# A change to a kernel

A Trainium2 kernel in raw Bass. Each change is traced through the code before it is run; then its result is given, and at the end why.

## The inputs

From the reference program:

~~~python
kernel_name = 'mk_seq_preln_d1_jaxref_r8_f59ed2'
_drawn_inputs = setup_inputs
def setup_inputs(seed: int=0):
    np.random.seed(seed)
    _w = jnp.asarray
    def _L0_attn_setup():
        import jax, jax.numpy as jnp
        import numpy as np
        NUM_HEADS = 16
        def _stablemax3_s(x):
            pos = 1.0 + x * (1.0 + 0.5 * x * (1.0 + x / 3.0))
            neg = 1.0 / (1.0 - x * (1.0 - 0.5 * x * (1.0 - x / 3.0)))
            return jnp.where(x >= 0, pos, neg)
        def stablemax3(logits, axis=-1):
            logits = logits - jnp.max(logits, axis=axis, keepdims=True)
            s = _stablemax3_s(logits)
            return s / jnp.sum(s, axis=axis, keepdims=True)
        key = jax.random.key(seed)
        k1, k2, k3 = jax.random.split(key, 3)
        B, S, D = (2, 256, 128)
        x = jax.random.normal(k1, (B, S, D), dtype=jnp.float32)
        w_qkv = jax.random.normal(k2, (3 * D, D), dtype=jnp.float32) * 0.02
        w_out = jax.random.normal(k3, (D, D), dtype=jnp.float32) * 0.02
        b_out = jnp.zeros((D,), dtype=jnp.float32)
        return {'x': x, 'w_qkv': w_qkv, 'w_out': w_out, 'b_out': b_out}
    _L0_attn_in = _L0_attn_setup()
    def _L0_ffn_setup():
        import jax, jax.numpy as jnp
        import numpy as np
        B, S, D, F, E, K = (4, 256, 128, 512, 4, 2)
        key = jax.random.key(seed)
        k = jax.random.split(key, 6)
        x = jax.random.normal(k[0], (B, S, D), jnp.float32)
        router_w = jax.random.normal(k[1], (D, E), jnp.float32) * D ** (-0.5)
        router_b = jnp.zeros((E,), jnp.float32)
        w1 = jax.random.normal(k[2], (E, D, F), jnp.float32) * 0.02
        w3 = jax.random.normal(k[3], (E, D, F), jnp.float32) * 0.02
        w2 = jax.random.normal(k[4], (E, F, D), jnp.float32) * 0.02
        return {'x': x, 'router_w': router_w, 'router_b': router_b, 'w1': w1, 'w3': w3, 'w2': w2}
    _L0_ffn_in = _L0_ffn_setup()
    _d = {'L0_attn_x': _L0_attn_in['x'], 'L0_attn_w_qkv': _L0_attn_in['w_qkv'], 'L0_attn_w_out': _L0_attn_in['w_out'], 'L0_attn_b_out': _L0_attn_in['b_out'], 'L0_ffn_router_w': _L0_ffn_in['router_w'], 'L0_ffn_router_b': _L0_ffn_in['router_b'], 'L0_ffn_w1': _L0_ffn_in['w1'], 'L0_ffn_w3': _L0_ffn_in['w3'], 'L0_ffn_w2': _L0_ffn_in['w2']}
    _x0 = _d['L0_attn_x']
    _d['L0_attn_x'] = jax.random.normal(jax.random.fold_in(jax.random.key(seed), 1), (32, 256, 128), dtype=_x0.dtype)
    del _x0
    return _d
def setup_inputs(seed=0):
    import zlib
    import numpy as np
    out = dict(_drawn_inputs(seed))
    spreads = {'L0_attn_b_out': (0.0, 0.1), 'L0_ffn_router_b': (0.0, 0.8)}
    factors = {'L0_attn_w_qkv': 8.0,
     'L0_attn_w_out': 8.0,
     'L0_ffn_router_w': 8.0,
     'L0_ffn_w1': 6.373,
     'L0_ffn_w3': 6.343,
     'L0_ffn_w2': 6.352}
    for name, (base, spread) in spreads.items():
        noise = np.random.default_rng([zlib.crc32(name.encode()), seed]).standard_normal(out[name].shape)
        drawn = base * np.exp(spread * noise) if base else spread * noise
        out[name] = jnp.asarray(drawn.astype(out[name].dtype))
    for name, factor in factors.items():
        out[name] = (out[name] * factor).astype(out[name].dtype)
    return out
~~~

## The kernel

This version passes the check below. Parts that the changes do not touch are left out, as marked.

~~~python
from contextlib import ExitStack
import numpy as np
import concourse.bass as bass
from concourse import mybir
P = 128
S = 256
D = 128
H = 16
NG = 4
E = 4
F = 512
TS = 256
PR = D + 2
F32 = mybir.dt.float32
F32R = mybir.dt.float32r
U32 = mybir.dt.uint32
I32 = mybir.dt.int32
ALU = mybir.AluOpType
ACT = mybir.ActivationFunctionType
AX = mybir.AxisListType
ROOT = 0.596071637983322
SQB = -1.5 * ROOT
QC = 2.0 / ROOT - ROOT * ROOT / 4.0
BIG23 = 8388608.0
def sizes(NB):
    return NB * S + TS, 2 * NB * S // TS + E - 1
def row_constants(NB):
    reg, nt = sizes(NB)
    parts = {
        "eoff": np.tile(np.arange(E) * reg, 4),
        "kval": np.repeat([0, 1], 16),
        "eval": np.tile(np.arange(E), 4),
# ... lines 33 to 36 left out
        "t4": np.repeat(np.arange(nt), E),
        "t256": TS * np.arange(nt),
    }
    at, n = {}, 0
# ... lines 41 to 44 left out
class Queues:
    def __init__(self, new_sem, rings):
        self.new_sem = new_sem
        self.rings = rings
        self.sems = {}
        self.value = {}
        self.count = {}
        self.q = {e: [] for e in ("sp", "pe", "act", "dve", "pool")}
    def sem_of(self, key):
        name = key[0]
        if name in self.rings:
            name = f"{name}_{key[1] % self.rings[name]}"
        if name not in self.sems:
            self.sems[name] = self.new_sem(f"s_{name}")
            self.count[name] = 0
        return name
    def put(self, eng, key, waits, fn, inc=1):
        sem = None
        if key is not None:
            sem = self.sem_of(key)
            self.count[sem] += inc
            assert key not in self.value, key
            self.value[key] = (sem, self.count[sem])
        self.q[eng].append((waits, fn, sem, inc))
    def dma(self, eng, key, waits, fn):
        self.put(eng, key, waits, fn, 16)
    def emit(self, name, eng):
# ... lines 72 to 98 left out
):
    NB = x.shape[0]
    SCALE = float(D // H) ** -0.5
    with ExitStack() as ctx:
        def sb(name, cols, dt=F32, rows=P):
            return ctx.enter_context(nc.sbuf_tensor(name, [rows, cols], dt))
        def sem(name):
            return ctx.enter_context(nc.semaphore(name))
        psum = ctx.enter_context(nc.psum_tensor("ps", [P, 4096], F32))
        UNIT = [psum[:, 1024 * i:1024 * (i + 1)] for i in range(3)]
        PO = psum[:, 3072:3584]
        PM = psum[:, 3584:4096]
        scr = nc.dram_tensor("scr_qk", [4, 2, P, 3 * S], F32, kind="Internal").ap()
        REG, NT = sizes(NB)
        NTOK = NB * S
        NP = NB // 2
        CROW, _ = row_constants(NB)
        slots = nc.dram_tensor("slots", [E * REG + TS, PR], F32, kind="Internal").ap()
        wscr = nc.dram_tensor("wscr", [E * P, 5 * F], F32, kind="Internal").ap()
        x1d = nc.dram_tensor("x1d", [NB, S, D], F32, kind="Internal").ap()
        zd = nc.dram_tensor("zd", [2 * NTOK, D], F32, kind="Internal").ap()
        scm = nc.dram_tensor("scr_m", [4, 2 * H, S], F32, kind="Internal").ap()
# ... lines 121 to 123 left out
        def cc(name):
            o, n = CROW[name]
            return crow[:, o:o + n]
# ... lines 127 to 132 left out
        X = [sb(f"X{i}", S) for i in range(8)]
        XN = [sb(f"XN{i}", S) for i in range(2)]
        XT = [sb(f"XT{i}", S) for i in range(4)]
        ST = [sb(f"ST{i}", 12) for i in range(2)]
        MV = [sb(f"MV{i}", 4) for i in range(2)]
        LR = [sb(f"LR{i}", 8) for i in range(2)]
        cst = sb("cst", 2)
        HL = [sb(f"HL{i}", 4 * S, F32R) for i in range(2)]
        KS = [sb(f"KS{i}", NG * S, F32R) for i in range(3)]
        QS = [sb(f"QS{i}", H * S, F32R) for i in range(3)]
        MN = [sb(f"MN{i}", 2 * H) for i in range(2)]
        MW = [sb(f"MW{i}", 2 * H) for i in range(2)]
        MH = [sb(f"MH{i}", 4 * H, F32R) for i in range(2)]
        MR = [sb(f"MR{i}", S, F32R, 2 * H) for i in range(2)]
        VA = [sb(f"VA{i}", 4 * 384) for i in range(2)]
        SQ = [sb(f"SQ{i}", 1024) for i in range(2)]
        T = [sb(f"T{i}", 2048) for i in range(4)]
        OS = [sb(f"OS{i}", 512) for i in range(2)]
        RC = [sb(f"RC{i}", 32) for i in range(2)]
        AT = [sb(f"AT{i}", S) for i in range(2)]
        ATT = [sb(f"ATT{i}", S) for i in range(2)]
        PL = [sb(f"PL{i}", 4 * PR) for i in range(2)]
        ST2 = [sb(f"ST2{i}", 12) for i in range(2)]
        MV2 = [sb(f"MV2{i}", 4) for i in range(2)]
        LR2 = [sb(f"LR2{i}", 8) for i in range(2)]
        X2T = [sb(f"X2T{i}", S) for i in range(2)]
        LG, RK, PS = sb("LG", 16), sb("RK", 16), sb("PS", 16)
        GT, EQ = sb("GT", 64), sb("EQ", 64)
        OH = [sb(f"OH{i}", 32) for i in range(2)]
        SEL = [sb(f"SEL{i}", 16) for i in range(2)]
        AC = sb("AC", 4 * (2 * NB + 1))
        TP, PT = sb("TP", 32), sb("PT", 32)
        LK, GE = sb("LK", 8), sb("GE", 12)
        GA = sb("GA", 4 * NB)
        IX = [sb(f"IX{i}", 8, U32) for i in range(2)]
        CN, DN, CU, DV = sb("CN", E), sb("DN", 5), sb("CU", 5), sb("DV", 4)
        FA, FL, CT, DC, VV = sb("FA", 4), sb("FL", 4), sb("CT", 20), sb("DC", 5), sb("VV", 5)
        GEQ, GP = sb("GEQ", 4 * NT), sb("GP", 4 * NT)
        BT, BU, EF = sb("BT", NT), sb("BU", NT), sb("EF", NT)
        TB = sb("TB", 2 * NT, I32)
        PX = sb("PX", 8, U32)
        PAD = sb("PAD", PR)
        WB = [sb(f"WB{i}", 5 * F, F32R) for i in range(2)]
        XG = [sb(f"XG{i}", 2 * PR) for i in range(3)]
        XH = [sb(f"XH{i}", TS, F32R) for i in range(2)]
        XL = [sb(f"XL{i}", TS, F32R) for i in range(2)]
        SI = [sb(f"SI{i}", 512) for i in range(2)]
        HH = [sb(f"HH{i}", 4 * TS) for i in range(2)]
        Y = [sb(f"Y{i}", TS) for i in range(2)]
        ZI = [sb(f"ZI{i}", 2, U32) for i in range(2)]
        Q = Queues(sem, {
            "x": 8, "qkw": 4, "kqd": 3, "kq": 3, "mrw": 4, "mrr": 4, "x1s": 8, "sc": 3, "wt": 2, "xg": 3, "z": 2,
            "fz": 3, "fx": 3, "out": 3})
        put, dma = Q.put, Q.dma
        def load(key, dst, src):
            dma("sp", key, [], lambda e: e.dma_start(dst, src))
        load(("sqs",), sqs[:, :], squares)
        load(("crow",), crow[:, :], rows[0].partition_broadcast(P))
        load(("rw",), rw[:, :], r_w)
        load(("rb",), rb[:, :], r_b.partition_broadcast(P))
        load(("wqk",), wqk[:, :], w_qk)
        load(("wv",), wv[:, :], w_v)
        load(("wo",), wo[:, :], w_o)
        load(("bo",), bo[:, :], b_o.partition_broadcast(P))
        put("dve", ("cst",), [], lambda e: [e.memset(cst[:, 0:1], -0.5), e.memset(cst[:, 1:2], -0.5)][-1])
        put("dve", ("wqs",), [("wqk",)],
            lambda e: e.tensor_scalar(wqk[:, D:], wqk[:, D:], -SCALE, None, ALU.mult))
        for i in range(3):
            put("pool", ("qzero", i), [], lambda e, i=i: e.memset(QS[i][:, :].bitcast(F32), 0.0))
            put("dve", ("kone", i), [], lambda e, i=i: e.memset(KS[i][96:P, :].bitcast(F32), 1.0))
        for i in range(2):
            put("dve", ("vzero", i), [], lambda e, i=i: e.memset(VA[i][:, :], 0.0))
            put("dve", ("vone", i), [("vzero", i)], lambda e, i=i: e.memset(
                VA[i][:, :].rearrange("p (a m c) -> p a m c", a=4, c=48)[:, :, :, 8:9], 1.0))
        Q.q["act"].append(([], lambda e: e.preload_act_table_set("natural_log_exp_and_others"), None, 0))
        def load_x(b):
            dma("sp", ("x", b), [("x1s", b - 8), ("xn2", b - 8, 1)] if b >= 8 else [], lambda e: e.dma_start(
                X[b % 8][:, :].rearrange("p (t d) -> p t d", t=2), x[b].rearrange("(t p) d -> p t d", p=P)))
        def ln_stats(b):
            st, mv, X_ = ST[b % 2], MV[b % 2], X[b % 8]
            for t in range(2):
                put("dve", ("lst", b, t), [("x", b)],
                    lambda e, t=t: e.bn_stats(st[:, 6 * t:6 * t + 6], X_[:, D * t:D * t + D]))
            for t in range(2):
                put("dve", ("lag", b, t), [("lst", b, t), ("lrs", b - 2) if b >= 2 else None],
                    lambda e, t=t: e.bn_aggr(mv[:, 2 * t:2 * t + 2], st[:, 6 * t:6 * t + 6]))
        def ln_norm(b):
# ... lines 220 to 231 left out
            put("pool", ("xb", b), [("bo",), ("xn", b, 1)],
                lambda e: e.tensor_tensor(X_[:, :].rearrange("p (t d) -> p t d", t=2),
                                          X_[:, :].rearrange("p (t d) -> p t d", t=2),
                                          bo[:, :].unsqueeze(1).to_broadcast([P, 2, D]), ALU.add))
        misc_free = [None]
        def qk(b):
            xt, hl = XT[b % 4], HL[b % 2]
            hlf = hl[:, :].bitcast(F32)
            def pe(e):
                e.matmul(PM[:, 0:S], wqk[:, 0:D], xt[:, :], start=True, stop=True)
                return e.matmul(PM[:, S:2 * S], wqk[:, D:], xt[:, :], start=True, stop=True)
            put("pe", ("qkp", b), [("xT", b), ("wqs",), misc_free[0]], pe)
            put("act", ("hi", b), [("qkp", b), ("qkw", b - 2) if b >= 2 else None],
                lambda e: e.copy(hl[:, S:3 * S], PM[:, :]))
            put("dve", ("lo", b), [("hi", b)],
                lambda e: e.tensor_tensor(
                    bass.AP(hl[:, :].tensor, 0, [[4 * S, P], [3 * S, 2], [1, S]]),
                    PM[:, :].rearrange("p (a t) -> p a t", a=2),
                    hlf[:, S:3 * S].rearrange("p (a t) -> p a t", a=2), ALU.subtract))
            misc_free[0] = ("lo", b)
        def qk_move(b):
            hl, ks, qs = HL[b % 2], KS[b % 3], QS[b % 3]
            sc = scr[b % 4]
            o, KQ = sc.offset, P * 3 * S
            def w1(e):
                return e.dma_start(bass.AP(sc.tensor, o, [[3 * S, P], [KQ + S, 2], [1, 2 * S]]),
                                   hl[:, :].bitcast(F32).rearrange("p (a c) -> p a c", a=2))
            def w2(e):
                return e.dma_start(bass.AP(sc.tensor, o + 2 * S, [[3 * S, P], [KQ - 2 * S, 2], [1, S]]),
                                   hl[:, S:3 * S].bitcast(F32).rearrange("p (a c) -> p a c", a=2))
            dma("sp", ("qkw", 2 * b), [("hi", b), ("lo", b)] + ([("kq", b - 4)] if b >= 4 else []), w1)
            dma("sp", ("qkw", 2 * b + 1), [], w2)
            w = [("qkw", 2 * b), ("qkw", 2 * b + 1), ("qzero", b % 3), ("kone", b % 3)]
            w += [("W", b - 3, 7)] if b >= 3 else []
            def rk(e):
                return e.dma_start(ks[0:96, :].bitcast(F32).rearrange("p (g t) -> p g t", g=NG),
                                   bass.AP(sc.tensor, o, [[S, 96], [32 * 3 * S, NG], [1, S]]))
            def rq(j):
                return lambda e: e.dma_start(
                    qs[24 * j:24 * j + 24, :].bitcast(F32).rearrange("p (g j s) -> p g j s", g=NG, j=4)[:, :, j, :],
                    bass.AP(sc.tensor, o + KQ + j * 24 * S, [[S, 24], [32 * 3 * S, NG], [1, S]]))
            dma("sp", ("kqd", b), w, rk)
            for j in range(4):
                dma("sp", ("kq", b) if j == 3 else ("kqd", b, j), [], rq(j))
        units = []
        def unit(key):
            n = len(units)
            units.append(key)
            return UNIT[n % 3], (units[n - 3] if n >= 3 else None)
        def S_pe(b, u):
            g, st = u // 2, u % 2
            ps, free = unit(("mn", b, u))
            ks, qs = KS[b % 3], QS[b % 3]
            def pe(e):
                for j in range(4):
                    r = e.matmul(ps[:, S * j:S * j + S],
                                 qs[0:96, (4 * g + j) * S + st * P:(4 * g + j) * S + st * P + P],
                                 ks[0:96, S * g:S * g + S], start=True, stop=True)
                return r
            put("pe", ("S", b, u), [("kqd", b, 2), ("kq", b), free], pe)
            return ps
        def S_dve(b, u, ps):
            g, st = u // 2, u % 2
            put("dve", ("mn", b, u), [("S", b, u), ("mw", b - 2) if b >= 2 else None],
                lambda e: e.tensor_reduce(MN[b % 2][:, H * st + 4 * g:H * st + 4 * g + 4],
                                          ps.rearrange("p (j t) -> p j t", j=4), AX.X, ALU.min))
        def m_split(b):
            mn, mw, mh = MN[b % 2], MW[b % 2], MH[b % 2]
            mhr = mh[:, :].rearrange("p (t c h) -> p t c h", t=2, c=2)
            put("pool", ("mw", b), [("mn", b, 7), ("mlo", b - 2) if b >= 2 else None],
                lambda e: e.tensor_scalar(mw[:, :], mn[:, :], -1.0, 1.0 + ROOT, ALU.mult, ALU.add))
            put("dve", ("mhi", b), [("mw", b), ("mT", b - 2) if b >= 2 else None],
                lambda e: e.tensor_copy(mhr[:, :, 0, :], mw[:, :].rearrange("p (t h) -> p t h", t=2)))
            put("dve", ("mlo", b), [("mhi", b)],
                lambda e: e.tensor_tensor(mhr[:, :, 1, :], mw[:, :].rearrange("p (t h) -> p t h", t=2),
                                          mhr[:, :, 0, :].bitcast(F32), ALU.subtract))
        def m_rows(b):
            mh, mr = MH[b % 2], MR[b % 2]
            def pe(e):
                for t in range(2):
                    r = e.transpose(PM[0:32, P * t:P * t + P], mh[:, 32 * t:32 * t + 32].bitcast(F32), idn)
                return r
            put("pe", ("mT", b), [("mlo", b), misc_free[0]], pe)
            put("act", ("mr", b), [("mT", b), ("mrw", b - 2) if b >= 2 else None],
                lambda e: e.copy(mr[:, :], PM[0:32, 0:S]))
            misc_free[0] = ("mr", b)
            dma("sp", ("mrw", b), [("mr", b), ("mrr", b - 4) if b >= 4 else None],
                lambda e: e.dma_start(scm[b % 4], mr[:, :].bitcast(F32)))
            dma("sp", ("mrr", b), [("mrw", b)],
                lambda e: e.dma_start(QS[b % 3][96:98, :].bitcast(F32), scm[b % 4].rearrange("(c h) s -> c (h s)", c=2)))
        def W_pe(b, u):
            g, tt = u // 2, u % 2
            ps, free = unit(("T", b, u))
            ks, qs = KS[b % 3], QS[b % 3]
            def pe(e):
                for j in range(2):
                    r = e.matmul(ps[:, 512 * j:512 * j + 512], ks[:, S * g + P * tt:S * g + P * tt + P],
                                 qs[:, (4 * g + 2 * j) * S:(4 * g + 2 * j + 2) * S], start=True, stop=True)
                return r
            put("pe", ("W", b, u), [("mrr", b), free], pe)
            return ps
        def W_act(b, u, ps):
            n = 8 * b + u
            put("act", ("sq", n), [("W", b, u), ("T", (n - 2) // 8, (n - 2) % 8) if n >= 2 else None],
                lambda e: e.activation(SQ[n % 2][:, :], ps, ACT.Square, bias=SQB))
        def W_dve(b, u, ps):
            n = 8 * b + u
            g, tt = u // 2, u % 2
            gi = 4 * b + g
            put("dve", ("T", b, u), [("sq", n), ("PV", gi - 4) if gi >= 4 else None],
                lambda e: e.scalar_tensor_tensor(T[gi % 4][:, 1024 * tt:1024 * tt + 1024], SQ[n % 2][:, :], QC, ps,
                                                 ALU.add, ALU.mult))
        def ln_(b, g):
            gi = 4 * b + g
            put("act", ("ln", gi), [("T", b, 2 * g + 1)],
                lambda e: e.activation(T[gi % 4][:, :], T[gi % 4][:, :], ACT.Ln))
        def exp_(b, g):
            gi = 4 * b + g
            put("act", ("ex", gi), [("ln", gi)],
                lambda e: e.activation(T[gi % 4][:, :], T[gi % 4][:, :], ACT.Exp, scale=-1.0))
        def vx(b, b3):
            def pe(e):
                if b is not None:
                    for t in range(2):
                        r = e.matmul(PM[:, D * t:D * t + D], XT[b % 4][:, P * t:P * t + P], wv[:, :],
                                     start=True, stop=True)
                if b3 is not None:
                    for t in range(2):
                        r = e.transpose(PM[:, S + D * t:S + D * t + D], XN[b3 % 2][:, D * t:D * t + D], idn)
                return r
            wt = [misc_free[0]]
            if b is not None:
                wt += [("xT", b), ("wv",)]
            if b3 is not None:
                wt += [("xn", b3, 1), ("sqs",)]
            it = b if b is not None else b3 - 3
            put("pe", ("vxp", it), wt, pe)
            if b is not None:
                va = VA[b % 2]
                put("act", ("v", b), [("vxp", it), ("vone", b % 2), ("PV", 4 * b - 5) if b >= 2 else None],
                    lambda e: e.copy(va[:, :].rearrange("p (a m c) -> p a m c", a=4, c=48)[:, :, :, 0:8],
                                     PM[:, 0:S].rearrange("p (a m c) -> p a m c", a=4, c=8)))
                misc_free[0] = ("v", b)
            if b3 is not None:
                put("act", ("xT", b3), [("vxp", it), ("vxp", b3 - 4) if b3 >= 4 else None],
                    lambda e: e.copy(XT[b3 % 4][:, :], PM[:, S:2 * S]))
                misc_free[0] = ("xT", b3)
        def PV(b, g):
            gi = 4 * b + g
            va, t_ = VA[b % 2], T[gi % 4]
            half, i = g // 2, g % 2
            def pe(e):
                for tt in range(2):
                    for j in range(4):
                        c = (2 * tt + half) * 384 + 96 * j + 32 * i
                        r = e.matmul(PO[32 * j:32 * j + 32, S * half:S * half + S], va[:, c:c + 32],
                                     t_[:, 1024 * tt + S * j:1024 * tt + S * j + S],
                                     start=(i == 0 and tt == 0), stop=(i == 1 and tt == 1),
                                     skip_group_check=True, tile_position=(0, 32 * j))
                return r
            put("pe", ("PV", gi), [("ex", gi), ("v", b), ("os", b - 1) if b >= 1 else None], pe)
        def o_evac(b):
            put("act", ("os", b), [("PV", 4 * b + 3), ("oT", b - 2) if b >= 2 else None],
                lambda e: e.copy(OS[b % 2][:, :], PO))
        def o_norm(b):
            def pe(e):
                for c in range(4):
                    d = 2 * (c % 2) + c // 2
                    r = e.transpose(PM[:, P * d:P * d + P], OS[b % 2][:, P * c:P * c + P], idn)
                return r
# ... lines 402 to 409 left out
        def a_T(b):
            def pe(e):
                for t in range(2):
                    r = e.transpose(PM[:, P * t:P * t + P], AT[b % 2][:, P * t:P * t + P], idn)
                return r
            put("pe", ("aT", b), [("at", b), misc_free[0]], pe)
            put("act", ("att", b), [("aT", b), ("pr", b - 2) if b >= 2 else None],
                lambda e: e.copy(ATT[b % 2][:, :], PM[:, 0:S]))
            misc_free[0] = ("att", b)
        def proj(b):
            def pe(e):
                for t in range(2):
                    r = e.matmul(PM[:, D * t:D * t + D], ATT[b % 2][:, P * t:P * t + P], wo[:, :],
                                 start=True, stop=True)
                return r
            put("pe", ("pr", b), [("att", b), ("wo",), misc_free[0]], pe)
            put("dve", ("x1", b), [("pr", b), ("xb", b)],
                lambda e: e.tensor_tensor(X[b % 8][:, :], PM[:, 0:S], X[b % 8][:, :], ALU.add))
            misc_free[0] = ("x1", b)
        def store(b):
            dma("sp", ("x1s", b), [("x1", b)],
                lambda e: e.dma_start(x1d[b].rearrange("(t p) d -> p t d", p=P),
                                      X[b % 8][:, :].rearrange("p (t d) -> p t d", t=2)))
# ... lines 433 to 445 left out
        for x_ in range(E):
            dma("sp", ("w2d", x_), [], lambda e, x_=x_: e.dma_start(
                wscr[P * x_:P * x_ + P, 4 * F:5 * F].rearrange("f (c d) -> f c d", c=4),
                w2[x_].rearrange("(c f) d -> f c d", f=P)))
        prep = [("wh", 1), ("wo2", 1)]
        prep_w = prep + [("w2d", E - 1)]
        put("dve", ("z0",), [], lambda e: e.memset(AC[:, 0:E], 0.0))
        put("dve", ("z1",), [], lambda e: e.memset(DN[:, :], 0.0))
        put("dve", ("pd0",), [], lambda e: e.memset(PAD[:, :], 0.0))
        put("dve", ("pd1",), [("pd0",)], lambda e: e.memset(PAD[:, D:D + 1], 4.0 * NTOK))
        for a in range(2):
            dma("sp", ("pad", a), [("pd1",)], lambda e, a=a: e.dma_start(
                slots[E * REG + P * a:E * REG + P * a + P, :], PAD[:, :]))
        def ln2_stats(b):
            st, mv, X_ = ST2[b % 2], MV2[b % 2], X[b % 8]
            for t in range(2):
                put("dve", ("lst2", b, t), [("x1", b)],
                    lambda e, t=t: e.bn_stats(st[:, 6 * t:6 * t + 6], X_[:, D * t:D * t + D]))
            for t in range(2):
                put("dve", ("lag2", b, t), [("lst2", b, t), ("lrs2", b - 2) if b >= 2 else None],
                    lambda e, t=t: e.bn_aggr(mv[:, 2 * t:2 * t + 2], st[:, 6 * t:6 * t + 6]))
        def ln2_norm(b):
# ... lines 468 to 473 left out
            put("pool", ("lrs2", b), [("lve2", b), ("cst",)],
                lambda e: e.tensor_tensor(lr[:, 4:6], lr[:, 0:2], cst[:, :], ALU.pow))
            sent = [("sc", p - 2, 7)] if p >= 2 else []
            for t in range(2):
                q = 2 * (b % 2) + t
                put("pool", ("xn2", b, t), [("lrs2", b), ("lnm2", b), ("x2p", b - 4) if b >= 4 else None] + sent,
                    lambda e, t=t, q=q: e.tensor_scalar(pl[:, PR * q:PR * q + D], X_[:, D * t:D * t + D],
                                                        lr[:, 2 + t:3 + t], lr[:, 4 + t:5 + t], ALU.add, ALU.mult))
                put("pool", ("tok", b, t), [("sqs",)],
                    lambda e, t=t, q=q: e.tensor_scalar(pl[:, PR * q + D:PR * q + D + 1], iot, 2.0,
                                                        2.0 * (b * S + t * P), ALU.mult, ALU.add))
        def x2T(b):
            pl, xt = PL[b // 2 % 2], X2T[b % 2]
            def pe(e):
                for t in range(2):
                    q = 2 * (b % 2) + t
                    r = e.transpose(PM[:, D * t:D * t + D], pl[:, PR * q:PR * q + D], idn)
                return r
            put("pe", ("x2p", b), [("xn2", b, 1), misc_free[0]], pe)
            put("act", ("x2T", b), [("x2p", b), ("rp", b // 2 - 1) if b >= 2 else None],
                lambda e: e.copy(xt[:, :], PM[:, 0:S]))
            misc_free[0] = ("x2T", b)
        def rt(p, name, waits, fn):
            put("dve", ("rt", p, name), [("rt", p, w) if isinstance(w, str) else w for w in waits], fn)
        def lrt(*a):
            slow["dve"].append(lambda: rt(*a))
        def lput(eng, *a):
            slow[eng].append(lambda: put(eng, *a))
        def whole(fn):
            def f(e):
                with nc.allow_low_precision(reason="whole numbers below 2^24"):
                    return fn(e)
            return f
        slow = {"dve": [], "pool": []}
        def some(eng, n):
            for _ in range(min(n, len(slow[eng]))):
                slow[eng].pop(0)()
        def before(p, name):
            return ("rt", p - 1, name) if p else None
        def router(p):
            def pe(e):
                for q in range(4):
                    r = e.matmul(PM[:, E * q:E * q + E], X2T[q // 2][:, P * (q % 2):P * (q % 2) + P],
                                 rw[:, :], start=True, stop=True)
                return r
            put("pe", ("rp", p), [("x2T", 2 * p), ("x2T", 2 * p + 1), ("rw",), misc_free[0]], pe)
            rt(p, "lg", [("rp", p), ("rb",), before(p, "lo")],
               lambda e: e.tensor_tensor(LG[:, :].rearrange("p (q e) -> p q e", e=E),
                                         PM[:, 0:16].rearrange("p (q e) -> p q e", e=E),
                                         rb[:, :].unsqueeze(1).to_broadcast([P, 4, E]), ALU.add))
            misc_free[0] = ("rt", p, "lg")
        def choices(p):
            oh, sel, pl = OH[p % 2], SEL[p % 2], PL[p % 2]
# ... lines 527 to 545 left out
            def earlier():
                for q in range(4):
                    n = 4 * p + q
                    put("pool", ("ac", n), [("rt", p, "sel"), ("z0",), ("ac", n - 1) if n else None],
                        lambda e, n=n, q=q: e.tensor_tensor(AC[:, E * n + E:E * n + 2 * E], AC[:, E * n:E * n + E],
                                                            sel[:, E * q:E * q + E], ALU.add))
            slow["dve"].append(earlier)
            lrt(p, "fe", ["oh", before(p, "lk")],
               lambda e: e.tensor_tensor(TP[:, 0:16], oh[:, 0:16], cc("eval"), ALU.mult))
            sent = [("sc", p - 2, 7)] if p >= 2 else []
            lrt(p, "e0", ["fe"] + sent,
               lambda e: e.tensor_reduce(pl[:, :].rearrange("p (q c) -> p q c", q=4)[:, :, PR - 1],
                                         TP[:, 0:16].rearrange("p (q e) -> p q e", e=E), AX.X, ALU.add))
            lrt(p, "lo", ["e0"],
# ... lines 560 to 567 left out
        def places(p):
            oh, sel, pl, ix = OH[p % 2], SEL[p % 2], PL[p % 2], IX[p % 2]
            ga = GA[:, :].rearrange("p (q k) -> p q k", k=2)[:, 4 * p:4 * p + 4, :]
            def pe(e):
                e.matmul(PM[:, 16:20], one, AC[:, 16 * p + 16:16 * p + 20], start=True, stop=True)
                e.matmul(PM[:, 0:16], one, AC[:, 16 * p:16 * p + 16], start=True, stop=False)
                return e.matmul(PM[:, 0:16], tri, sel[:, :], start=False, stop=True)
            put("pe", ("pp", p), [("ac", 4 * p + 3), ("rt", p, "sel"), misc_free[0]], pe)
            rt(p, "ps", [("pp", p), before(p, "pt")],
               lambda e: e.tensor_tensor(PS[:, :], PM[:, 0:16], cc("eoff"), ALU.add))
            rt(p, "cn", [("pp", p)],
               lambda e: e.tensor_copy(CN[:, :], PM[:, 16:20]))
            misc_free[0] = ("rt", p, "cn")
            lrt(p, "pt", ["ps", before(p, "sm")],
               lambda e: e.tensor_tensor(PT[:, :].rearrange("p (k a) -> p k a", k=2),
                                         oh[:, :].rearrange("p (k a) -> p k a", k=2),
                                         PS[:, :].unsqueeze(1).to_broadcast([P, 2, 16]), ALU.mult))
            sent = [("sc", p - 2, 7)] if p >= 2 else []
            lrt(p, "sm", ["pt"] + sent,
               whole(lambda e: e.tensor_reduce(ix[:, :], PT[:, :].rearrange("p (a e) -> p a e", e=E),
                                               AX.X, ALU.add)))
            def send():
                for i in range(8):
                    k, q = i // 4, i % 4
                    lput("pool", ("sc", p, i), [("rt", p, "sm"), ("rt", p, "e0"), ("tok", 2 * p + 1, 1)],
                         lambda e, k=k, q=q: e.indirect_dma_start(
                             out=slots[:, :], in_=pl[:, PR * q:PR * q + PR], in_offset=None,
                             out_offset=bass.IndirectOffsetOnAxis(ap=ix[:, 4 * k + q:4 * k + q + 1], axis=0)), 16)
            slow["dve"].append(send)
# ... lines 597 to 600 left out
        def schedule(s, p, t0, n, last):
            def st(name, waits, fn):
                put("dve", ("sd", s, name), [("sd", s, w) if isinstance(w, str) else w for w in waits], fn)
            prev = ("sd", s - 1, "dn") if s else ("z1",)
            st("fa", [("rt", p, "cn"), prev],
               lambda e: e.tensor_scalar(FA[:, :], CN[:, :], 1.0 / TS, (0.5 if last else -0.5) * (TS - 1) / TS,
                                         ALU.mult, ALU.add))
            st("fb", ["fa"], lambda e: e.tensor_scalar(FL[:, :], FA[:, :], BIG23, BIG23, ALU.add, ALU.subtract))
            st("av", ["fb"], lambda e: e.tensor_tensor(FA[:, :], FL[:, :], DN[:, 0:4], ALU.subtract))
            st("ct", ["av", ("crow",)],
               lambda e: e.tensor_tensor(CT[:, :].rearrange("p (a c) -> p a c", c=4),
                                         FA[:, :].unsqueeze(1).to_broadcast([P, 5, 4]),
                                         cc("tri5").rearrange("p (a c) -> p a c", c=4), ALU.mult))
            st("cu", ["ct"], lambda e: e.tensor_reduce(CU[:, :], CT[:, :].rearrange("p (a c) -> p a c", c=4),
                                                       AX.X, ALU.add))
            st("cm", ["cu"], lambda e: e.tensor_scalar(CU[:, :], CU[:, :], float(n), None, ALU.min))
            st("dc", ["cm"], lambda e: e.tensor_tensor(DC[:, :], DN[:, :], CU[:, :], ALU.subtract))
            st("vv", ["dc"], lambda e: e.scalar_tensor_tensor(VV[:, :], DC[:, :], float(TS), cc("reg5"),
                                                              ALU.mult, ALU.add))
            st("dv", ["vv"], lambda e: e.tensor_tensor(DV[:, :], VV[:, 1:5], VV[:, 0:4], ALU.subtract))
            ge = GEQ[:, 0:4 * n].rearrange("p (t c) -> p t c", c=4)
            gp = GP[:, 0:4 * n].rearrange("p (t c) -> p t c", c=4)
            st("ge", ["cm"],
               lambda e: e.tensor_tensor(ge, CU[:, 1:5].unsqueeze(1).to_broadcast([P, n, 4]),
                                         cc("t4")[:, 0:4 * n].rearrange("p (t c) -> p t c", c=4), ALU.is_le))
            st("gp", ["ge", "dv"],
               lambda e: e.tensor_tensor(gp, ge, DV[:, :].unsqueeze(1).to_broadcast([P, n, 4]), ALU.mult))
            st("bt", ["gp"], lambda e: e.tensor_reduce(BT[:, 0:n], gp, AX.X, ALU.add))
            st("bu", ["bt", "vv"],
               lambda e: e.scalar_tensor_tensor(BU[:, 0:n], BT[:, 0:n], VV[:, 0:1], cc("t256")[:, 0:n],
                                                ALU.add, ALU.add))
            st("base", ["bu"],
               lambda e: e.tensor_scalar(TB[:, t0:t0 + n], BU[:, 0:n], float(E * REG), None, ALU.min))
            st("ef", ["ge"], lambda e: e.tensor_reduce(EF[:, t0:t0 + n], ge, AX.X, ALU.add))
            st("wb", ["ef"],
               lambda e: e.tensor_scalar(TB[:, NT + t0:NT + t0 + n], EF[:, t0:t0 + n], float(E - 1), float(P),
                                         ALU.min, ALU.mult))
            st("dd", ["dc"], lambda e: e.tensor_tensor(DN[:, 0:4], DC[:, 0:4], CU[:, 1:5], ALU.add))
            put("dve", ("sd", s, "dn"), [("sd", s, "dd"), ("sd", s, "wb"), ("sd", s, "base")],
                lambda e: e.memset(DN[:, 4:5], 0.0))
        def pads(p):
            put("dve", ("px",), [("rt", p, "cn"), ("crow",), ("sqs",)],
                lambda e: e.scalar_tensor_tensor(PX[:, :].rearrange("p (a e) -> p a e", a=2),
                                                 CN[:, :].unsqueeze(1).to_broadcast([P, 2, 4]), iot,
                                                 cc("pad8").rearrange("p (a e) -> p a e", a=2), ALU.add, ALU.add))
            for i in range(8):
                dma("pool", ("pw", i), [("px",), ("pd1",)],
                    lambda e, i=i: e.indirect_dma_start(
                        out=slots[:, :], out_offset=bass.IndirectOffsetOnAxis(ap=PX[:, i:i + 1], axis=0),
                        in_=PAD[:, :], in_offset=None))
        def tile_load(k, s, filled):
            wb, xg = WB[k % 2], XG[k % 3]
            def ldx(e):
                v = e.value_load(TB[0:1, k:k + 1], min_val=0, max_val=E * REG)
                return e.dma_start(xg[:, :].rearrange("p (a c) -> p a c", a=2),
                                   slots[bass.ds(v, TS), :].rearrange("(a p) c -> p a c", p=P))
            def ldw(e):
                v = e.value_load(TB[0:1, NT + k:NT + k + 1], min_val=0, max_val=(E - 1) * P)
                return e.dma_start(wb[:, :].bitcast(F32), wscr[bass.ds(v, P), :])
            dma("sp", ("wt", k), [("sd", s, "dn"), ("yp", k - 2) if k >= 2 else None] + prep_w, ldw)
            dma("sp", ("xg", k), [("zi", k - 3) if k >= 3 else None, ("pad", 1)] + filled, ldx)
        def tile_T(k):
            xg, xh, xl = XG[k % 3], XH[k % 2], XL[k % 2]
            def pe(e):
                for a in range(2):
                    r = e.transpose(PM[:, P * a:P * a + P], xg[:, PR * a:PR * a + D], idn)
                return r
            put("pe", ("gT", k), [("xg", k), misc_free[0]], pe)
            put("act", ("xh", k), [("gT", k), ("hp", k - 2, 1) if k >= 2 else None],
                lambda e: e.copy(xh[:, :], PM[:, 0:TS]))
            put("dve", ("xl", k), [("xh", k)],
                lambda e: e.tensor_tensor(xl[:, :], PM[:, 0:TS], xh[:, :].bitcast(F32), ALU.subtract))
            misc_free[0] = ("xl", k)
            put("dve", ("zi", k), [("xg", k), ("z", k - 2, 1) if k >= 2 else None],
                lambda e: e.scalar_tensor_tensor(
                    ZI[k % 2][:, :], xg[:, :].rearrange("p (a c) -> p a c", a=2)[:, :, PR - 1], EF[:, k:k + 1],
                    xg[:, :].rearrange("p (a c) -> p a c", a=2)[:, :, D], ALU.not_equal, ALU.add))
        def tile_h(k, half):
            ps, free = unit(("hh", k, half))
            wb, xh, xl, n = WB[k % 2], XH[k % 2], XL[k % 2], 2 * k + half
            def pe(e):
                for m in range(2):
                    for c in range(2):
                        o = ps[:, 512 * m + TS * c:512 * m + TS * c + TS]
                        col = 2 * F * m + P * (2 * half + c)
                        wh, wl = wb[:, col:col + P], wb[:, col + F:col + F + P]
                        e.matmul(o, wh, xh[:, :], start=True, stop=False, skip_group_check=True)
                        e.matmul(o, wh, xl[:, :], start=False, stop=False, skip_group_check=True)
                        r = e.matmul(o, wl, xh[:, :], start=False, stop=True, skip_group_check=True)
                return r
            put("pe", ("hp", k, half), [("xh", k), ("xl", k), ("wt", k), free], pe)
            put("act", ("si", n), [("hp", k, half), ("hh", (n - 2) // 2, n % 2) if n >= 2 else None],
                lambda e: e.activation(SI[n % 2][:, :], ps[:, 0:512], ACT.Silu))
            put("dve", ("hh", k, half), [("si", n), ("yp", k - 2) if k >= 2 else None],
                lambda e: e.tensor_tensor(HH[k % 2][:, 512 * half:512 * half + 512], SI[n % 2][:, :], ps[:, 512:1024],
                                          ALU.mult))
        def tile_y(k):
            wb, h = WB[k % 2], HH[k % 2]
            def pe(e):
                for a in range(2):
                    for c in range(4):
                        r = e.matmul(PM[:, D * a:D * a + D], h[:, TS * c + P * a:TS * c + P * a + P],
                                     wb[:, 4 * F + D * c:4 * F + D * c + D].bitcast(F32),
                                     start=(c == 0), stop=(c == 3), skip_group_check=True)
                return r
            put("pe", ("yp", k), [("hh", k, 0), ("hh", k, 1), misc_free[0]], pe)
            put("dve", ("y", k), [("yp", k)] + ([("z", k - 2, 1)] if k >= 2 else []),
                lambda e: e.tensor_copy(Y[k % 2][:, :], PM[:, 0:TS]))
            misc_free[0] = ("y", k)
            for a in range(2):
                dma("pool", ("z", k, a), [("y", k), ("zi", k)],
                    lambda e, a=a: e.indirect_dma_start(
                        out=zd[:, :], out_offset=bass.IndirectOffsetOnAxis(ap=ZI[k % 2][:, a:a + 1], axis=0),
                        in_=Y[k % 2][:, D * a:D * a + D], in_offset=None,
                        bounds_check=2 * NTOK - 1, oob_is_err=False))
        def combine(c, zs):
            zb = T[c % 3][:, :]
            xb = (SQ[0][:, :], SQ[1][:, :], T[3][:, 0:1024])[c % 3]
            w = [("out", c - 3)] if c >= 3 else [("PV", 4 * NB - 1)]
            dma("sp", ("fx", c), w + [("x1s", b) for b in range(4 * c, 4 * c + 4)],
                lambda e: e.dma_start(xb.rearrange("p (q d) -> p q d", q=8),
                                      x1d[4 * c:4 * c + 4].rearrange("b (t p) d -> p (b t) d", p=P)))
            dma("sp", ("fz", c), zs,
                lambda e: e.dma_start(zb.rearrange("p (q d) -> p q d", q=8),
                                      zd[8 * P * 2 * c:8 * P * 2 * (c + 1), :].rearrange("(q p k) d -> p q (k d)", p=P, k=2)))
            for k in range(2):
                for q in range(8):
                    g = 2 * (8 * c + q) + k
                    put("dve", ("fo", c, k, q), [("fz", c), ("fx", c), ("fo", c, 0, q) if k else None],
                        lambda e, k=k, q=q, g=g: e.scalar_tensor_tensor(
                            xb[:, D * q:D * q + D], zb[:, 2 * D * q + D * k:2 * D * q + D * k + D], GA[:, g:g + 1],
                            xb[:, D * q:D * q + D], ALU.mult, ALU.add))
            dma("sp", ("out", c), [("fo", c, 1, 7)],
                lambda e: e.dma_start(out[4 * c:4 * c + 4].rearrange("b (t p) d -> p (b t) d", p=P),
                                      xb.rearrange("p (q d) -> p q d", q=8)))
        LEAD = 14
        for i in range(-4, NB + 5):
            for k in range(8):
                has = lambda b: 0 <= b < NB
                n = 8 * i + k + LEAD
                sbt, su = n // 8, n % 8
# ... lines 742 to 773 left out
                    a_T(i - 1)
                if k == 7 and has(i - 1):
                    proj(i - 1)
                    store(i - 1)
                if k % 2 == 0:
                    pb, pg = (i, k // 2 - 2) if k >= 4 else (i - 1, k // 2 + 2)
                    if has(pb):
                        PV(pb, pg)
                if k % 2 == 0 and has(i if k >= 2 else i - 1):
                    ln_(*((i, k // 2 - 1) if k >= 2 else (i - 1, 3)))
                if k % 2 == 1 and has(i if k >= 3 else i - 1):
                    exp_(*((i, k // 2 - 1) if k >= 3 else (i - 1, 3)))
                if has(sbt):
                    S_dve(sbt, su, sps)
                if k == 6 and has(i + 4):
                    ln_stats(i + 4)
                    ln_norm(i + 4)
                if k == 0 and has(i - 2):
                    ln2_stats(i - 2)
                    ln2_norm(i - 2)
                if k == 2 and has(i + 1):
                    m_split(i + 1)
                if k == 3 and has(i - 1):
                    o_evac(i - 1)
        some("dve", 99)
        some("pool", 99)
        Q.q["act"].append(([], lambda e: e.preload_act_table_set("silu_and_others"), None, 0))
        pads(NP - 1)
        schedule(0, NP - 1, 0, NT, True)
        filled = [("sc", p, 7) for p in range(max(0, NP - 3), NP)] + [("pw", 7)]
        for k in range(NT + 2):
            if k < NT:
                tile_load(k, 0, filled)
            if 1 <= k <= NT:
                tile_T(k - 1)
                tile_h(k - 1, 0)
            if k >= 2:
                tile_y(k - 2)
            if 1 <= k <= NT:
                tile_h(k - 1, 1)
        zs = [("z", k, a) for k in range(NT - 2, NT) for a in (1,)]
        for c in range(NB // 4):
            combine(c, zs)
        Q.q["sp"].append(([("out", c) for c in range(max(0, NB // 4 - 3), NB // 4)], lambda e: e.nop(), None, 0))
        with nc.Block() as block:
            @block.sync
            def _(e):
                Q.emit("sp", e)
            @block.tensor
            def _(e):
                Q.emit("pe", e)
            @block.scalar
            def _(e):
                Q.emit("act", e)
            @block.vector
            def _(e):
                Q.emit("dve", e)
            @block.gpsimd
            def _(e):
                Q.emit("pool", e)
_OUTS = [((32, 256, 128), "float32")]
def kernel(**inputs):
    import numpy as _np
    import concourse.bacc as _bacc
    from concourse import mybir as _mybir
    from concourse.bass_utils import run_bass_kernel_spmd as _run
    x = _np.ascontiguousarray(inputs["L0_attn_x"])
    wqkv = _np.asarray(inputs["L0_attn_w_qkv"])
    perm = _np.arange(128).reshape(2, 2, 4, 8).transpose(0, 2, 1, 3).reshape(-1)
    k = _np.arange(128)
# ... lines 844 to 857 left out
    }
    nc = _bacc.Bacc("TRN2", target_bir_lowering=False, num_devices=1)
    arrays, args = {}, []
    for name, a in feeds.items():
        a = _np.ascontiguousarray(a)
        arrays[f"in_{name}_dram"] = a
        args.append(nc.dram_tensor(f"in_{name}_dram", a.shape, _mybir.dt.from_np(a.dtype), kind="ExternalInput").ap())
    for i, (shape, dtype) in enumerate(_OUTS):
        dt = _mybir.dt.from_np(_np.dtype(dtype))
        args.append(nc.dram_tensor(f"out_{i}_dram", (x.shape[0],) + shape[1:], dt, kind="ExternalOutput").ap())
# ... lines 868 to 872 left out
~~~

## The check

Each version is built for the chip and then run in the instruction-level simulator with its race detector on. The run must end, and the outputs must be finite and agree with the reference within bounds. A version can fail by a data race, a semaphore race, a deadlock, NaN or inf, wrong values, a read of memory that it has not written, or a refusal by the build. The simulator fills memory that was never written with NaN and refuses most reads of bytes that still belong to an earlier tile.

## Change 1, to the kernel above

~~~diff
--- before.py
+++ after.py
@@ -172,8 +172,8 @@
         TB = sb("TB", 2 * NT, I32)
         PX = sb("PX", 8, U32)
         PAD = sb("PAD", PR)
-        WB = [sb(f"WB{i}", 5 * F, F32R) for i in range(2)]
-        XG = [sb(f"XG{i}", 2 * PR) for i in range(3)]
+        WB = [QS[i][:, 0:5 * F] for i in range(3)]
+        XG = [sb(f"XG{i}", 2 * PR) for i in range(5)]
         XH = [sb(f"XH{i}", TS, F32R) for i in range(2)]
         XL = [sb(f"XL{i}", TS, F32R) for i in range(2)]
         SI = [sb(f"SI{i}", 512) for i in range(2)]
@@ -181,7 +181,7 @@
         Y = [sb(f"Y{i}", TS) for i in range(2)]
         ZI = [sb(f"ZI{i}", 2, U32) for i in range(2)]
         Q = Queues(sem, {
-            "x": 8, "qkw": 4, "kqd": 3, "kq": 3, "mrw": 4, "mrr": 4, "x1s": 8, "sc": 3, "wt": 2, "xg": 3, "z": 2,
+            "x": 8, "qkw": 4, "kqd": 3, "kq": 3, "mrw": 4, "mrr": 4, "x1s": 8, "sc": 3, "wt": 3, "xg": 5, "z": 2,
             "fz": 3, "fx": 3, "out": 3})
         put, dma = Q.put, Q.dma
         def load(key, dst, src):
@@ -648,8 +648,8 @@
                     lambda e, i=i: e.indirect_dma_start(
                         out=slots[:, :], out_offset=bass.IndirectOffsetOnAxis(ap=PX[:, i:i + 1], axis=0),
                         in_=PAD[:, :], in_offset=None))
-        def tile_load(k, s, filled):
-            wb, xg = WB[k % 2], XG[k % 3]
+        def tile_load(k, s, filled, w):
+            wb, xg = WB[k % 3], XG[k % 5]
             def ldx(e):
                 v = e.value_load(TB[0:1, k:k + 1], min_val=0, max_val=E * REG)
                 return e.dma_start(xg[:, :].rearrange("p (a c) -> p a c", a=2),
@@ -657,10 +657,12 @@
             def ldw(e):
                 v = e.value_load(TB[0:1, NT + k:NT + k + 1], min_val=0, max_val=(E - 1) * P)
                 return e.dma_start(wb[:, :].bitcast(F32), wscr[bass.ds(v, P), :])
-            dma("sp", ("wt", k), [("sd", s, "dn"), ("yp", k - 2) if k >= 2 else None] + prep_w, ldw)
-            dma("sp", ("xg", k), [("zi", k - 3) if k >= 3 else None, ("pad", 1)] + filled, ldx)
+            if w:
+                dma("sp", ("wt", k), [("sd", s, "dn"), ("yp", k - 3) if k >= 3 else ("W", NB - 1, 7)] + prep_w, ldw)
+            else:
+                dma("sp", ("xg", k), [("zi", k - 5) if k >= 5 else None, ("gT", k - 5) if k >= 5 else None, ("pad", 1), ("sd", s, "dn")] + filled, ldx)
         def tile_T(k):
-            xg, xh, xl = XG[k % 3], XH[k % 2], XL[k % 2]
+            xg, xh, xl = XG[k % 5], XH[k % 2], XL[k % 2]
             def pe(e):
                 for a in range(2):
                     r = e.transpose(PM[:, P * a:P * a + P], xg[:, PR * a:PR * a + D], idn)
@@ -677,7 +679,7 @@
                     xg[:, :].rearrange("p (a c) -> p a c", a=2)[:, :, D], ALU.not_equal, ALU.add))
         def tile_h(k, half):
             ps, free = unit(("hh", k, half))
-            wb, xh, xl, n = WB[k % 2], XH[k % 2], XL[k % 2], 2 * k + half
+            wb, xh, xl, n = WB[k % 3], XH[k % 2], XL[k % 2], 2 * k + half
             def pe(e):
                 for m in range(2):
                     for c in range(2):
@@ -695,18 +697,17 @@
                 lambda e: e.tensor_tensor(HH[k % 2][:, 512 * half:512 * half + 512], SI[n % 2][:, :], ps[:, 512:1024],
                                           ALU.mult))
         def tile_y(k):
-            wb, h = WB[k % 2], HH[k % 2]
+            wb, h = WB[k % 3], HH[k % 2]
             def pe(e):
                 for a in range(2):
                     for c in range(4):
-                        r = e.matmul(PM[:, D * a:D * a + D], h[:, TS * c + P * a:TS * c + P * a + P],
+                        r = e.matmul(PO[:, D * a:D * a + D], h[:, TS * c + P * a:TS * c + P * a + P],
                                      wb[:, 4 * F + D * c:4 * F + D * c + D].bitcast(F32),
                                      start=(c == 0), stop=(c == 3), skip_group_check=True)
                 return r
-            put("pe", ("yp", k), [("hh", k, 0), ("hh", k, 1), misc_free[0]], pe)
+            put("pe", ("yp", k), [("hh", k, 0), ("hh", k, 1), ("y", k - 1) if k else ("os", NB - 1)], pe)
             put("dve", ("y", k), [("yp", k)] + ([("z", k - 2, 1)] if k >= 2 else []),
-                lambda e: e.tensor_copy(Y[k % 2][:, :], PM[:, 0:TS]))
-            misc_free[0] = ("y", k)
+                lambda e: e.tensor_copy(Y[k % 2][:, :], PO[:, 0:TS]))
             for a in range(2):
                 dma("pool", ("z", k, a), [("y", k), ("zi", k)],
                     lambda e, a=a: e.indirect_dma_start(
@@ -801,16 +802,24 @@
         pads(NP - 1)
         schedule(0, NP - 1, 0, NT, True)
         filled = [("sc", p, 7) for p in range(max(0, NP - 3), NP)] + [("pw", 7)]
-        for k in range(NT + 2):
+        for k in range(3):
+            tile_load(k, 0, filled, False)
+        for k in range(3):
+            tile_load(k, 0, filled, True)
+        tile_T(0)
+        for k in range(NT + 1):
             if k < NT:
-                tile_load(k, 0, filled)
-            if 1 <= k <= NT:
-                tile_T(k - 1)
-                tile_h(k - 1, 0)
-            if k >= 2:
-                tile_y(k - 2)
-            if 1 <= k <= NT:
-                tile_h(k - 1, 1)
+                tile_h(k, 0)
+            if k + 3 < NT:
+                tile_load(k + 3, 0, filled, False)
+            if k + 1 < NT:
+                tile_T(k + 1)
+            if k < NT:
+                tile_h(k, 1)
+            if k:
+                tile_y(k - 1)
+                if k + 2 < NT:
+                    tile_load(k + 2, 0, filled, True)
         zs = [("z", k, a) for k in range(NT - 2, NT) for a in (1,)]
         for c in range(NB // 4):
             combine(c, zs)
~~~

### Trace

1. The diff, hunk by hunk.
 - `WB` stops being two tensors and becomes three views `QS[i][:, 0:5 * F]`; `XG` goes from 3 to 5 tensors.
 - Semaphore rings: `"wt"` 2 to 3, `"xg"` 3 to 5.
 - `tile_load` takes `w` and issues either the weight load or the token load. The new waits are `("yp", k - 3)` or `("W", NB - 1, 7)`, and `("zi", k - 5)`, `("gT", k - 5)`, `("sd", s, "dn")`.
 - `tile_T`, `tile_h` and `tile_y` index modulo 5 and 3.
 - `tile_y` accumulates in `PO` (columns 3072:3584) instead of `PM`. It waits on `("y", k - 1)` or `("os", NB - 1)`, and no longer sets `misc_free`.
 - The main loop is reordered: loads for 0..2 and `tile_T(0)` first; then per k `tile_h(k,0)`, token load k+3, `tile_T(k+1)`, `tile_h(k,1)`, `tile_y(k-1)`, weight load k+2.

2. Views and operands. `QS` has H*S = 4096 columns of F32R, and 5*F = 2560 fits. All 128 rows exist. The matmul reads `wb[:, col:col + P]` with the same dtype F32R as before, and the largest column is 4*512 + 384 + 128 = 2560. SBUF falls by 2*10240 bytes per partition and grows by 2*260*4 = 2080, so space closes.

3. Does a weight load overwrite live `QS`? With NB = 32, batches 29, 30 and 31 use `QS[2]`, `QS[0]` and `QS[1]`. Their last reader is `W_pe`, and `("W", NB - 1, 7)` is the last W unit. The Trainium skill's PSUM page says matmuls start and complete in program order, so earlier W units and the S reads before them are finished too. The writers `kq` and `mrr` were waited on by those matmuls. Loads 0, 1 and 2 each carry this wait; load 3 waits on `("yp", 0)`, which follows both `hp(0, *)` on PE. That closes the alias.

4. Are all loads issued once? Token loads: 0,1,2, then k+3 for k = 0..NT-4, reaching 66 with NT = 2*32*256/256 + 3 = 67. Weight loads: 0,1,2, then k+2 for k = 1..64, giving 3..66. Each is complete. On ring reuse, `wt` k shares a semaphore with k-3, and `yp(k-3)` comes after `hp(k-3)`, which waited on that load. `xg` k shares with k-5, and both readers `gT(k-5)` and `zi(k-5)` are waited on. No two in-flight loads share a semaphore.

5. `PO` as the output bank. Its previous reader is the ACT copy `("os", b)`; `yp(0)` waits on `("os", 31)`, later ones on `("y", k - 1)`. The two groups, a = 0 and a = 1, run one after the other, each with `start` on c = 0, so clearing the bank's bits loses no open sum. `PM` is now used by `gT` alone, whose `misc_free` is `("xl", k)`; that read follows the ACT read `xh`. The bank is ordered.

6. `XH`/`XL` and `HH`. `xh(k)` waits on `("hp", k - 2, 1)`. In iteration 1, `tile_T(2)` needs `hp(0,1)`, put in iteration 0. `hh(k, *)` waits on `("yp", k - 2)`; for k = 2 that is `yp(0)`, put on PE in iteration 1, ahead of `hp(2,0)`. These buffers have their waits in reachable order.

7. `ZI` remains `range(2)`, and `tile_T` still puts `("zi", k)` on the DVE queue with waits `[("xg", k), ("z", k - 2, 1) if k >= 2 else None]`. Is `z(k-2)` still able to finish before this instruction blocks the engine?
 In the old loop, iteration k put `tile_T(k-1)`, whose `zi(k-1)` waits on `z(k-3)`, while `tile_y(k-3)` was put in iteration k-1. That was already ahead on the queue.

8. The new DVE queue, by hand:
 - before the loop: xl(0), zi(0)
 - k = 0: hh(0,0), xl(1), zi(1), hh(0,1)
 - k = 1: hh(1,0), xl(2), zi(2), hh(1,1), y(0)
 - k = 2: hh(2,0), xl(3), zi(3), hh(2,1), y(1)
 `zi(2)` waits on `("z", 0, 1)`. That DMA sits on pool with waits `[("y", k), ("zi", k)]`, so it needs `y(0)`. `y(0)` is on DVE two entries behind `zi(2)`.

9. Can anything let `y(0)` pass `zi(2)`? The Trainium skill's PSUM page calls the VectorE queue strict FIFO, and `put` appends to one list per engine. The emitter's body is left out, but the order comes from `self.q[eng].append`. So the cycle is zi(2) -> z(0,1) -> y(0) -> DVE order -> zi(2). No data timing enters it.

10. Would something meet the machine earlier? PE proceeds through gT(2), then `hp(1,1)`. Its unit is number n, freed by `hh(0,0)`, three units before; that one has completed. `yp(0)` needs `hh(0,1)`, also complete, and the wait on `("os", 31)` is met. So PE computes tile 0's output, which DVE never copies. `gT(3)` needs `xg(3)` and `xl(2)` and runs, `hp(2,0)` can run on its freed unit from `hh(0,1)`, and `hp(2,1)` then waits on `hh(1,0)`, which is done. `yp(1)` waits on `hh(1,1)`, behind the blocked `zi(2)`. Everything drains to a halt with no invalid read on the way.

11. A middle trip, k = 30, has the same form: zi(31) waits on z(29,1), and y(29) is put later in that iteration. In iteration k = 65, `tile_T(66)` does so too. The cycle recurs on every trip from k = 1 to 65.

12. Weighing. The aliased weights, the rings and the moved output bank close. The reordered loop puts `tile_T(k+1)` ahead of `tile_y(k-1)` while the two-deep `ZI` still ties zi(k+1) to z(k-1). This stop is certain on every schedule and is met at tile 2, before any output is stored. The forecast is a deadlock.

Verdict before the run: it deadlocks (chance of passing: 3 in 100).

### Result

The version deadlocked.

~~~text
DeadlockException: Deadlock detected!
simulate(): machine quiescent with 11 timeline(s) still parked — deadlock:
  Core 0: DVE waits for PL, PL waits for DVE.
  Core 0: DVE is stuck at I-15232 (TensorScalarPtr, kernel.py:677): s_z_0 (Sem230) is 0 and must be >= 32. PL I-17655 (DMACopy, kernel.py:713) would add 16, but comes 2 instructions after I-17652, where PL is stuck; 67 more instructions would add to it.
  Core 0: PL is stuck at I-17652 (EventSemaphore, just before kernel.py:713): s_y (Sem229) is 0 and must be >= 1. DVE I-15236 (TensorCopy, kernel.py:710) would add 1, but comes 2 instructions after I-15232, where DVE is stuck; 66 more instructions would add to it.
  Core 0: SP is stuck at I-947 (TensorLoad, kernel.py:658): s_yp (Sem228) is 1 and must be >= 2. PE I-7469 (Matmult, kernel.py:704) would add 1, but comes 8 instructions after I-7461, where PE is stuck; 65 more instructions would add to it.
  Core 0: ACT is stuck at I-11873 (Activation, kernel.py:695): s_hh (Sem225) is 3 and must be >= 4. DVE I-15234 (TensorTensor, kernel.py:697) 
~~~

## Trying a fix

Steps 8 and 9 found this ring. DVE at line 677 is `zi(2)`, needing `s_z_0` at 32, the two scatters of tile 0; PL before line 713 needs `s_y` at 1, `y(0)`, two DVE instructions later. SP and ACT are parked behind; the message is cut in ACT's entry.

~~~diff
--- before.py
+++ after.py
@@ -180,5 +180,5 @@
         HH = [sb(f"HH{i}", 4 * TS) for i in range(2)]
         Y = [sb(f"Y{i}", TS) for i in range(2)]
-        ZI = [sb(f"ZI{i}", 2, U32) for i in range(2)]
+        ZI = [sb(f"ZI{i}", 2, U32) for i in range(3)]
         Q = Queues(sem, {
             "x": 8, "qkw": 4, "kqd": 3, "kq": 3, "mrw": 4, "mrr": 4, "x1s": 8, "sc": 3, "wt": 3, "xg": 5, "z": 2,
@@ -674,7 +674,7 @@
                 lambda e: e.tensor_tensor(xl[:, :], PM[:, 0:TS], xh[:, :].bitcast(F32), ALU.subtract))
             misc_free[0] = ("xl", k)
-            put("dve", ("zi", k), [("xg", k), ("z", k - 2, 1) if k >= 2 else None],
+            put("dve", ("zi", k), [("xg", k), ("z", k - 3, 1) if k >= 3 else None],
                 lambda e: e.scalar_tensor_tensor(
-                    ZI[k % 2][:, :], xg[:, :].rearrange("p (a c) -> p a c", a=2)[:, :, PR - 1], EF[:, k:k + 1],
+                    ZI[k % 3][:, :], xg[:, :].rearrange("p (a c) -> p a c", a=2)[:, :, PR - 1], EF[:, k:k + 1],
                     xg[:, :].rearrange("p (a c) -> p a c", a=2)[:, :, D], ALU.not_equal, ALU.add))
         def tile_h(k, half):
@@ -712,5 +712,5 @@
                 dma("pool", ("z", k, a), [("y", k), ("zi", k)],
                     lambda e, a=a: e.indirect_dma_start(
-                        out=zd[:, :], out_offset=bass.IndirectOffsetOnAxis(ap=ZI[k % 2][:, a:a + 1], axis=0),
+                        out=zd[:, :], out_offset=bass.IndirectOffsetOnAxis(ap=ZI[k % 3][:, a:a + 1], axis=0),
                         in_=Y[k % 2][:, D * a:D * a + D], in_offset=None,
                         bounds_check=2 * NTOK - 1, oob_is_err=False))
~~~

With three `ZI` tensors, `zi(k+1)` waits on `z(k-2)`, whose `y(k-2)` was put one iteration earlier, ahead on DVE. The `z` ring stays at 2: `z(k-1)` shares the semaphore with `z(k-3)`, but follows `y(k-1)`, which waits on `z(k-3, 1)`, so its increments cannot race with the new wait. One extra `ZI` takes 8 bytes a partition before padding. A hidden fault in the aliased weights or `PO` is the remaining risk; the waits seem to close both. Chance of passing: 91 in 100.

The patched version passed the check.

The pass confirms that the stop is gone and that the check accepts the `QS` weights, the deeper rings and the `PO` output, though no hunk of the change was tested alone and the patched version was not run on a chip. The patch cures the fault: a third `ZI` lets the wait reach one tile further back. It gives up no part of the change, only a small tensor. Putting `tile_y(k - 1)` ahead of `tile_T(k + 1)` would be another place, at the cost of the new order.

## Why change 1 failed

An instruction in an in-order queue cannot wait, even through a DMA on another queue, on work placed later in its own queue. The code keeps one list per engine, and the Trainium skill's PSUM page calls VectorE's queue strict FIFO. The old loop put `tile_y(k - 3)` one trip before `tile_T(k - 1)`, so the needed `y` was already ahead on DVE. No timing enters, so a chip would hang too (not run).

The trace in hindsight. Steps 7 to 9 decided it, and they hold. Step 9 took the queue order from `self.q[eng].append`, because the body of `emit` is left out; the failing run bears that order out. Step 10 also placed the halt of PE at `yp(1)` rightly. The patched version passed with the aliased `QS` weights, the three- and five-deep rings and the `PO` output kept, so the simulator did not object to what steps 2 to 6 closed.

To carry over. When a software-pipelined loop moves one stage ahead of another, write out each in-order engine queue for the first trips. Check that no instruction waits, even through a DMA on another queue, on something placed later in its own queue.
